# A change to a kernel

A Trainium2 kernel in raw Bass. Each change is traced through the code before it is run; then its result is given, and at the end why.

## The inputs

From the reference program:

~~~python
kernel_name = 'mk_conv_preact_d4_conv_nchw16_832dc0'
~~~

The reference program's inputs, by name, type and shape:

~~~text
x: float32 [8, 16, 512, 512]
L0_conv_w: float32 [16]
L0_conv_b: float32 [1]
L1_conv_w_real: float32 [16, 16, 3, 3]
L1_conv_w_imag: float32 [16, 16, 3, 3]
L1_conv_b_real: float32 [16]
L1_conv_b_imag: float32 [16]
L2_conv_weight_int8: float32 [16, 16, 3, 3]
L2_conv_scale_weight: float32 [16]
L2_conv_bias: float32 [16]
L3_conv_weight: float32 [16, 16, 3, 3]
~~~

## The kernel

This version passes the check below. Parts that the changes do not touch are left out, as marked.

~~~python
import concourse.bass as bass
from concourse import mybir
from contextlib import ExitStack
import numpy as np
C, H, W = 16, 512, 512
BANDS = 8
J = H // BANDS
P = 128
ITEMS = J + 1
HALF = W // 2
NE = HALF // 2 + 1
NO = HALF // 2
XH = NO + NE + 1
HB = BANDS // 2
# ... lines 15 to 28 left out
MAGIC = 1.5 * 2.0 ** 23
def halves(a):
    hi = a.astype(np.float16)
    return hi, (a - hi.astype(np.float64)).astype(np.float16)
def tables():
# ... lines 34 to 36 left out
    s2, c2 = p // C, p % C
    t["ident"] = np.eye(P, dtype=np.float32)
    t["gmean1"] = ((c1[:, None] // 2 == c1[None, :] // 2) / 16.0).astype(np.float32)
    t["gmean2"] = ((c2[:, None] // 2 == c2[None, :] // 2) / 16.0).astype(np.float32)
    t["perm"] = ((s1[:, None] == 0) & (c1[:, None] == c2[None, :])).astype(np.float32)
    t["bandmask"] = (s1[:, None] == np.arange(BANDS)[None, :]).astype(np.float32)
    phi = 2 * np.pi * (J * s1[:, None] + np.arange(J)[None, :]) / H
    t["trig"] = np.stack([np.ones_like(phi), np.cos(phi), np.sin(phi)], -1).astype(np.float32)
    sums = np.zeros((P, J, HB, C), np.float32)
    sums[p, :, 0:3, c1] = t["trig"]
    t["sumw"] = sums.reshape(P, J, HP)
    slot = s1 % HB
    t["gmean_dc"] = ((slot[:, None] == 0) & (c1[:, None] // 2 == c1[None, :] // 2)) * np.float32(0.5)
    source = np.array([0, 1, 2, -1, 0, -1, -1, -1])[s1]
    t["join"] = ((slot[:, None] == source[None, :]) & (c1[:, None] == c1[None, :])).astype(np.float32)
# ... lines 52 to 86 left out
    vm = np.zeros((P, 4, HB), np.float32)
# ... lines 88 to 98 left out
    back = np.zeros((ITEMS, P, P), np.float16)
    for j in range(J):
        f = kappa * np.cos(2 * np.pi * (J * np.arange(BANDS) + j) / H)
        g = kappa * np.sin(2 * np.pi * (J * np.arange(BANDS) + j) / H)
        (fh, fl), (gh, gl) = halves(f), halves(g)
        one = np.full(BANDS, kappa, np.float16)
        blk = np.stack([one, one, fh, fh, fl, gh, gh, gl])
        for c in range(C):
            back[j + 1, c::C, c::C] = blk
# ... lines 108 to 113 stand in the diff
    eng.wait_ge(sem, value)
    eng.sem_inc(passed, 1)
def program(nc, x, w0, b0, w1r, w1i, b1r, b1i, w2, sw2, b2, w3, out):
    f32, f16 = mybir.dt.float32, mybir.dt.float16
    ALU = mybir.AluOpType
    ACT = mybir.ActivationFunctionType
    AX = mybir.AxisListType.X
    B = x.shape[0]
    consts = {k: nc.inline_tensor(v, name="c_" + k).ap() for k, v in tables().items()}
    gscr = nc.dram_tensor("row_weights", (ITEMS, P, GW), f16, kind="Internal").ap()
    x2s = nc.dram_tensor("after_layer1", (B, H, C, W), f32, kind="Internal").ap()
    ctx = ExitStack()
    with ctx:
        def sb(name, shape, dt=f32, c=ctx):
            return c.enter_context(nc.sbuf_tensor(name, shape, dt))
        def ps(name, shape, c=ctx):
            return c.enter_context(nc.psum_tensor(name, shape, f32))
        def sem(name, c=ctx):
            return c.enter_context(nc.semaphore(name))
        X = sb("X", [P, J, 2, HALF])
        Xf = X[:, :, :, :].rearrange("p j a w -> p j (a w)")
# ... lines 135 to 138 left out
        passed = sem("passed")
# ... lines 140 to 146 left out
        with ExitStack() as p1:
# ... lines 148 to 155 left out
            fwd_0 = sb("fwd_0", [P, 1, 2, NO + 2], f16, p1)
            fwd_2 = sb("fwd_2", [P, 1, 2, NO + 2], f16, p1)
            fwd_odd = sb("fwd_odd", [P, 2, 2, NO], f16, p1)
            inv_even = sb("inv_even", [P, 2, 2, HALF], f16, p1)
            inv_odd = sb("inv_odd", [P, 2, 2, NO], f16, p1)
# ... lines 161 to 178 left out
            pM = ps("pM", [P, 4, W], p1)
            pP = ps("pP", [P, 2, W], p1)
# ... lines 181 to 191 left out
            def image_view(b):
                return x[b].rearrange("c (s j) w -> s c j w", s=BANDS)
# ... lines 194 to 206 left out
            def mixing_scales(link):
# ... lines 208 to 210 left out
                nc.vector.sem_inc(small_in, 1)
            def mixing_bias(link, small_n):
                nc.vector.wait_ge(small_out, small_n + 1)
                link(nc.vector.tensor_tensor(bias_y[:, :], bias0[:, :], pS[:, 2:3], ALU.subtract))
                nc.vector.sem_inc(mix_ready, 1)
# ... lines 216 to 218 left out
            def quarter(dst, left, j, r, c, start, stop):
                return nc.tensor.matmul(dst[c * HP:(c + 1) * HP], left, Xf[r * HP:(r + 1) * HP, j], start=start, stop=stop)
# ... lines 221 to 227 left out
            with ExitStack() as p0:
                trig = sb("trig", [P, J, 3], f32, p0)
                bandmask = sb("bandmask", [P, BANDS], f32, p0)
# ... lines 231 to 235 left out
                maskh = sb("maskh", [P, HB], f16, p0)
# ... lines 237 to 242 left out
                comph = sb("comph", [P, 2, 2, 2, 144], f16, p0)
                gbuf = sb("gbuf", [P, 3, 2, GW], f16, p0)
# ... lines 245 to 251 left out
                unused_0 = sb("unused_0", [P, 2 * W], mybir.dt.bfloat16, p0)
# ... lines 253 to 262 left out
                first = [(t, consts[n]) for n, t in (
                    ("trig", trig), ("half_band", half_band), ("edgemask", edgemask))]
                loads = [(t, consts[n]) for n, t in (
# ... lines 266 to 269 left out
                def spread_hi(k, c, s):
                    return nc.scalar.activation(
                        gbuf[:, k, :, 0:3 * GB].rearrange("p t (x s o) -> p t x s o", s=HB, o=C)[:, :, :, s],
                        comph[:, c, 0].rearrange("p t (x o) -> p t x o", o=C), ACT.Identity, scale=half_band[:, s:s + 1])
# ... lines 274 to 280 left out
                with nc.Block() as block:
                    @block.sync
                    def _(sp):
                        def repeated(dst, src, done):
                            flat = whole(dst) if len(dst.shape) == 2 else whole(dst).rearrange("p a b o -> p (a b o)")
                            sp.dma_start(flat, src.unsqueeze(0).broadcast_to([BANDS, C, flat.shape[1]])).then_inc(done, 16)
                        for src, dst in ((w1r, vr), (w1i, vi)):
                            repeated(dst, src, tables_in)
                        for dst, src in first:
                            sp.dma_start(whole(dst), src).then_inc(tables_in, 16)
                        pairs = gscr[1:J + 1].rearrange("(n t) p w -> n p t w", t=2)
                        for n in range(PAIRS):
# ... lines 293 to 295 left out
                            if n == 1:
                                repeated(mix0c, w0, setup_in)
                                for dst, src in ((bre, b1r), (bim, b1i)):
                                    sp.dma_start(whole(dst), src.rearrange("(c a) -> c a", a=1).unsqueeze(0).broadcast_to([BANDS, C, 1])).then_inc(setup_in, 16)
# ... lines 300 to 308 left out
                    n_tables = 16 * (len(first) + 2)
                    n_setup = 16 * (len(loads) + 1 + 3)
                    @block.scalar
                    def _(act):
                        def chunk(c):
                            act.dma_start(Xf[:, 4 * c:4 * c + 4], image_view(0)[:, :, 4 * c:4 * c + 4]).then_inc(image_in[c], 16)
                        def stream(p):
# ... lines 316 to 320 left out
                        for n in range(PAIRS):
# ... lines 322 to 328 left out
                            elif n >= PAIRS - 3:
                                stream(n - PAIRS + 3)
                        act.sem_inc(sum_x_done, 1)
                        act.sem_inc(sq_x_done, 1)
                        for p in range(PAIRS):
                            act.wait_ge(staged_0[p % 3], (p // 3 + 1) * 16)
                            act.wait_ge(sum_x_done, p + 1)
                            nc.scalar.activation(unused_0[:, :], stage_0[:, p % 3], ACT.Square,
                                                 accum_out=sq_x[:, p:p + 1]).then_inc(sq_x_done, 1)
                            act.wait_ge(sq_x_done, p + 2)
                            nc.scalar.activation(unused_0[:, :], stage_0[:, p % 3], ACT.Identity,
                                                 accum_out=sum_x[:, p:p + 1]).then_inc(sum_x_done, 1)
                            if p >= 1 and p + 2 < PAIRS:
                                stream(p + 2)
                        for c in range(J // 4):
                            act.wait_ge(image_in[c], 16)
                        for k in range(4):
                            act.sem_inc(loaded[k], 16 * (J // 4))
                    @block.vector
                    def _(dve):
                        for k in range(3):
                            dve.sem_inc(stored[k], 16)
# ... lines 351 to 366 left out
                        dve.sem_inc(masks_ready, 1)
                        flat = [v[:, :].rearrange("p a b o -> p (a b o)") for v in (base, wc, ws)]
                        def moments(j):
                            dve.wait_ge(image_in[j // 4], 16)
                            return nc.vector.bn_stats(stats_0[:, j], Xf[:, j])
# ... lines 372 to 396 left out
                        link(nc.vector.tensor_tensor(mix0[:, :].rearrange("p (s o) -> p s o", o=C),
                                                     mix0c[:, :].unsqueeze(1).broadcast_to([P, BANDS, C]),
# ... lines 399 to 409 left out
                        with dve.Fori(0, J // 4) as g:
                            for k in range(2):
# ... lines 412 to 414 left out
                                nc.vector.tensor_reduce(ymin[:, bass.ds(g * 2 + k, 1)], y, AX, ALU.min).then_inc(pair_free, 1)
# ... lines 416 to 429 left out
                        dve.sem_inc(edge_ready, 1)
                        links[0] = link.n
                    @block.tensor
                    def _(pe):
                        pe.sem_inc(pair_free, 1)
                        small(0, pS[:, 0:2], gmean1[:, :], mv[:, :])
                        small(1, pS[:, 2:3], mix0[:, :], rm[:, :])
                        for i in range(PAIRS):
                            if i > 1:
                                wait_alone(pe, pair_free, i, passed)
# ... lines 440 to 451 left out
            with ExitStack() as pm:
# ... lines 453 to 463 left out
                unused = sb("unused", [P, W], mybir.dt.bfloat16, pm)
# ... lines 465 to 498 left out
                def s_(n):
                    return sem(n, pm)
# ... lines 501 to 517 left out
                pads_ready = s_("pads_ready")
# ... lines 519 to 530 left out
                def _(sp):
                    for k in range(4):
                        sp.sem_inc(stored[k], 16)
                    def row_weights(b, u, k):
# ... lines 535 to 539 left out
                        sp.dma_start(back[:, k], consts["back"][u]).then_inc(gw_in[k], 16)
                    def store(b, j, k, n):
                        wait_alone(sp, stored[k], (b * (J // 4) + n + 1) * 16, passed)
                        sp.wait_ge(x2_ready, b * J + j + 1)
                        sp.dma_start(x2s[b].rearrange("(s j) c w -> j s c w", s=BANDS)[j], Xf[:, j]).then_inc(stored[k], 16)
                    def load(b, j, k, n, more):
                        wait_alone(sp, loaded[k], (b * (J // 4) + n) * 16, passed)
                        wait_alone(sp, tile_stats, (b - 1) * J + j + 1, passed)
                        wait_alone(sp, sq2_done, (b - 1) * J + j + 1 + 4, passed)
                        wait_alone(sp, stored[k], ((b - 1) * (J // 4) + n + 2) * 16, passed)
                        if more:
                            sp.dma_start(Xf[:, j], image_view(b)[:, :, j]).then_inc(loaded[k], 16)
                        else:
                            sp.dma_start(Xf[:, j], x2s[0].rearrange("(j s) c w -> (s c) j w", s=BANDS)[:, j]).then_inc(loaded[k], 16)
                    def stream(b, p, s):
                        wait_alone(sp, sum_x_done, (b - 1) * PAIRS + p, passed)
                        sp.dma_start(stage[:, s].rearrange("p (t w) -> p t w", t=2),
                                     image_view(b)[:, :, bass.ds(2 * p, 2)]).then_inc(staged[s], 16)
# ... lines 558 to 590 left out
                def _(pool):
                    nc.gpsimd.memset(dif[:, HALF:HALF + 1], 0.0)
                    nc.gpsimd.memset(zs[:, :, :], 0.0)
                    nc.gpsimd.memset(xh[:, :, :, :, :], 0.0).then_inc(pads_ready, 1)
                    pool.wait_ge(pads_ready, 1)
                    pool.sem_inc(dif_free, 1)
# ... lines 597 to 599 left out
                    def add_relu(b, j, k):
                        pool.wait_ge(leaky_done, b * J + j + 1)
                        nc.gpsimd.tensor_tensor(Xf[:, j], Xf[:, j], rl[:, k], ALU.add).then_inc(added_pool, 1)
# ... lines 603 to 638 left out
                def _(act):
# ... lines 640 to 646 left out
                    def squares(b, g, k):
                        act.wait_ge(added_pool, b * (J // 4 * 3) + g * 3 + BY_POOL[k] + 3)
                        act.wait_ge(sq_done, b * (J // 4 * 2) + g * 2 + k + 1)
                        nc.scalar.activation((unused, rhi)[k][:, :], Xf[:, g * 4 + k], ACT.Square, bias=shift[:, :],
                                             accum_out=sq1[:, k, bass.ds(g, 1)]).then_inc(sq_done, 1)
# ... lines 652 to 671 left out
                    def squares2(b, j, k):
                        act.wait_ge(x2_ready, b * J + j + 1)
                        act.wait_ge(sq2_done, b * J + j + 4)
                        nc.scalar.activation(unused[:, :], Xf[:, j], ACT.Square, bias=mean_1[:, 1:2],
                                             accum_out=sq2[:, bass.ds(j, 1)]).then_inc(sq2_done, 1)
                    def next_squares(b, p, s, n):
                        wait_alone(act, staged[s], ((b - 1) * (PAIRS // 2) + n + 1) * 16, passed)
                        wait_alone(act, sum_x_done, b * PAIRS + p + 1, passed)
                        nc.scalar.activation(unused_x[:, :], stage[:, s], ACT.Square,
                                             accum_out=sq_x[:, bass.ds(p, 1)]).then_inc(sq_x_done, 1)
                    def next_sums(b, p, s):
                        wait_alone(act, sq_x_done, b * PAIRS + p + 2, passed)
                        nc.scalar.activation(unused_x[:, :], stage[:, s], ACT.Identity,
                                             accum_out=sum_x[:, bass.ds(p, 1)]).then_inc(sum_x_done, 1)
# ... lines 686 to 714 left out
                    act.wait_ge(pads_ready, 1)
                    act.sem_inc(sq_done, 2)
                    act.sem_inc(added_pool, 3)
                    act.sem_inc(sq2_done, 4)
                    def image(b, more):
# ... lines 720 to 730 left out
                        nc.scalar.activation(es, pE, ACT.Identity, accum_out=rows[:, 0:1]).then_inc(rows_ready, 1)
# ... lines 732 to 745 left out
                    for b in range(max(B - 2, 0), B):
                        act.sem_inc(sum_x_done, PAIRS)
                        act.sem_inc(sq_x_done, PAIRS)
                        image(b, False)
                @block.tensor
                def _(pe):
                    pe.sem_inc(z_done, Z_CREDIT)
                    def next_pair(b, p):
                        for t in range(2):
                            wait_alone(pe, loaded[(2 * p + t) % 4], ((b + 1) * (J // 4) + p // 2 + 1) * 16, passed)
                        wait_alone(pe, pair_free, (b + 1) * PAIRS + p + 1, passed)
                        mix_pair(p, pE, pS)
                    def mix(b, j):
# ... lines 759 to 761 left out
                        elif k == 2:
                            wait_alone(pe, added_dve, b * (J // 4) + j // 4, passed)
                        else:
                            wait_alone(pe, leaky_done, b * J + j - 3, passed)
# ... lines 766 to 768 left out
                    def row_sums(b, j):
                        k = j % 4
                        if k == 2:
                            wait_alone(pe, added_dve, b * (J // 4) + j // 4 + 1, passed)
                        else:
                            wait_alone(pe, added_pool, b * (J // 4 * 3) + j // 4 * 3 + BY_POOL[k] + 3, passed)
# ... lines 775 to 781 left out
                    def step(b, i, k4, on):
# ... lines 783 to 830 left out
                        if on(3):
                            edge = isinstance(i, int) and i == 3
# ... lines 833 to 845 left out
                    pe.wait_ge(pads_ready, 1)
                    def image(b, last):
# ... lines 848 to 860 left out
                        for i in range(ITEMS + 3):
# ... lines 862 to 866 left out
                            if not last and i >= LAG and i % 2 == 0:
                                if i == LAG:
                                    wait_alone(pe, mix_ready, b + 2, passed)
# ... lines 870 to 882 left out
                def _(dve):
                    def pair_max(b, p):
# ... lines 885 to 887 left out
                        nc.vector.tensor_reduce(ymax[:, bass.ds(p, 1)], pair, AX, ALU.max)
                    def pair_min(b, p):
                        if b == B - 1:
                            return
                        nc.vector.tensor_reduce(ymin[:, bass.ds(p, 1)], pair, AX, ALU.min).then_inc(pair_free, 1)
# ... lines 893 to 895 left out
                    def x1_linear(b, g, k):
                        dve.wait_ge(y_done, b * J + g * 4 + k + 1)
                        nc.vector.scalar_tensor_tensor(out=Xf[:, g * 4 + k], in0=pM[:, k], scalar=lin0[:, :], in1=Xf[:, g * 4 + k],
                                                       op0=ALU.mult, op1=ALU.add).then_inc(lin_done, 1)
                    def x1_tile(b, g):
                        dve.wait_ge(leaky_done, b * J + g * 4 + 3)
                        nc.vector.tensor_tensor(Xf[:, g * 4 + 2], pM[:, 2], Xf[:, g * 4 + 2], ALU.add).then_inc(added_dve, 1)
                    def x1_moments(b, g):
                        dve.wait_ge(added_dve, b * (J // 4) + g + 1)
                        nc.vector.bn_stats(stats_1[:, g, 0], Xf[:, g * 4 + 2])
                        dve.wait_ge(added_pool, b * (J // 4 * 3) + g * 3 + 3 + 3)
                        nc.vector.bn_stats(stats_1[:, g, 1], Xf[:, g * 4 + 3]).then_inc(bn_done, 1)
                    def even_part(link, b, u, k):
                        if isinstance(u, int) and u == 0:
# ... lines 910 to 919 left out
                            link(nc.vector.tensor_tensor(Xf[:, 0], Xf[:, 0], biasrow[:, :], ALU.add))
                        else:
                            j = u - 1
                            dve.wait_ge(zo_ready, b * J + u)
                            nc.vector.scalar_tensor_tensor(out=X[:, j], in0=pZ[:, 0:HALF].unsqueeze(1).broadcast_to([P, 2, HALF]),
                                                           scalar=1.0 / (Y_SCALE * I_SCALE), in1=X[:, j], op0=ALU.mult, op1=ALU.add,
                                                           accum_out=sum2[:, bass.ds(j, 1)]).then_inc(z_free, 1)
# ... lines 927 to 929 left out
                    def step(link, b, i, k, on, p=None):
                        o = (k + 1) % 2
                        q = b * ITEMS
                        whole_tile = on(5) and not (isinstance(i, int) and i == 5)
# ... lines 934 to 940 left out
                        if whole_tile:
                            j = i - 6
                            dve.wait_ge(x2_ready, b * J + j + 1)
                            nc.vector.tensor_reduce(tmax[:, bass.ds(j, 1)], Xf[:, j], AX, ALU.max)
                        if on(1):
                            dve.wait_ge(xh_hi, q + i)
                            scale = (EDGE_XH_SCALE / F_SCALE if isinstance(i, int) and i == 1
# ... lines 948 to 953 left out
                        if whole_tile:
                            nc.vector.tensor_reduce(tmin[:, bass.ds(j, 1)], Xf[:, j], AX, ALU.min).then_inc(tile_stats, 1)
# ... lines 956 to 963 left out
                    dve.wait_ge(pads_ready, 1)
                    N_IMAGE = 59
                    for b in range(B):
# ... lines 967 to 972 left out
                        link(nc.vector.tensor_reduce(ext_row[:, :], pS[0:2, 0:P].rearrange("p (s c) -> p c s", s=BANDS), AX, ALU.max))
                        nc.vector.tensor_copy(ext_rows[:, :].rearrange("p (s c) -> p s c", s=BANDS),
                                              ext_row[:, :].unsqueeze(1).broadcast_to([2, BANDS, C])).then_inc(small_in, 1)
# ... lines 976 to 994 left out
                        dve.sem_inc(scale0_ready, 1)
# ... lines 996 to 1004 left out
                        wait_alone(dve, bn_done, (b + 1) * (J // 4), passed)
# ... lines 1006 to 1010 left out
                        wait_alone(dve, sq_done, (b + 1) * (J // 4 * 2) + 2, passed)
# ... lines 1012 to 1029 left out
                        dve.sem_inc(norm1_ready, 1)
                        for i in range(LAG + 1):
                            step(link, b, i, i % 2, lambda n, i=i: 0 <= i - n < ITEMS)
                            if i == 2:
                                wait_alone(dve, sum_x_done, (b + 1) * PAIRS + 1, passed)
                                link(nc.vector.tensor_reduce(mv[:, 0:1], sum_x[:, :], AX, ALU.add))
                                wait_alone(dve, sq_x_done, (b + 1) * PAIRS + 1, passed)
# ... lines 1037 to 1048 left out
                        dve.sem_inc(passed, 1)
# ... lines 1050 to 1055 left out
                        wait_alone(dve, tile_stats, (b + 1) * J, passed)
# ... lines 1057 to 1059 left out
                        wait_alone(dve, sq2_done, (b + 1) * J + 4, passed)
# ... lines 1061 to 1070 left out
                        nc.vector.tensor_copy(saved[:, b, 1:2], rstd[:, :])
                        link(nc.vector.tensor_tensor(saved[:, b, 2:3], lk[:, 0:1], rstd[:, :], ALU.mult))
                        for p in range(PAIRS - 3, PAIRS):
                            pair_max(b, p)
                            pair_min(b, p)
# ... lines 1076 to 1084 stand in the diff
            ones = sb("ones", [1, P], f32, p2)
            half_pow = sb("half_pow2", [P, 1], f32, p2)
            taps2 = sb("taps2", [P, 3, P], f16, p2)
            halo2 = sb("halo2", [96, P], f16, p2)
            taps3 = sb("taps3", [P, 3, 2, P], f16, p2)
            halo3 = sb("halo3", [HALO3, 3, P], f16, p2)
            bias2 = sb("bias2", [P, 1], f32, p2)
            wscale2 = sb("wscale2", [P, 1], f32, p2)
            oscale2 = sb("oscale2", [P, 1], f32, p2)
            per_chan = sb("per_chan", [P, B, 3], f32, p2)
            qscale = sb("qscale", [P, B], f32, p2)
            qbias = sb("qbias", [P, B], f32, p2)
# ... lines 1097 to 1099 left out
            pS = ps("pS2", [P, W], p2)
            with ExitStack() as p0:
                w2c = sb("w2c", [P, 3, 3, C], f32, p0)
                w3c = sb("w3c", [P, 3, 3, C], f32, p0)
                tapmask = sb("tapmask", [P, 3, BANDS], f32, p0)
# ... lines 1105 to 1108 left out
                hs3h = sb("hs3h", [HALO3, 3, P], f16, p0)
# ... lines 1110 to 1115 left out
                with nc.Block() as block:
                    @block.sync
                    def _(sp):
                        n = 0
                        def load(dst, src):
                            nonlocal n
                            n += 16
                            sp.dma_start(dst, src).then_inc(done, 16)
                        done = taps_in
                        load(perm[:, :], consts["perm"])
                        load(wscale2[:, :], sw2.rearrange("(c a) -> c a", a=1).unsqueeze(0).broadcast_to([BANDS, C, 1]))
                        load(tapmask[:, :, :], consts["tapmask"])
                        for dst, src in ((w2c, w2), (w3c, w3)):
                            load(dst[:, :].rearrange("p b a o -> p (b a o)"),
                                 src.rearrange("c b a o -> c (b a o)").unsqueeze(0).broadcast_to([BANDS, C, 144]))
# ... lines 1131 to 1133 left out
                        load(hs2[0:3 * C, 0:C], w2[:, :, 0])
                        load(hs2[3 * C:6 * C, P - C:P], w2[:, :, 2])
                        for d in range(3):
                            load(hs3[0:3 * C, d, 0:C], w3[:, d, 0].unsqueeze(1).broadcast_to([C, 3, C]))
                            load(hs3[3 * C:6 * C, d, P - C:P], w3[:, d, 2].unsqueeze(1).broadcast_to([C, 3, C]))
                        load(hs3[6 * C:HALO3, 1], b2.rearrange("(a n) -> a n", a=1).unsqueeze(1).broadcast_to([2, BANDS, C]))
                        load(bias2[:, :], b2.rearrange("(c a) -> c a", a=1).unsqueeze(0).broadcast_to([BANDS, C, 1]))
                        load(gmean2[:, :], consts["gmean2"])
                        load(hi_rows[:, :], consts["hi_rows"])
# ... lines 1143 to 1146 left out
                    def _(dve):
# ... lines 1148 to 1152 left out
                        dve.sem_inc(zeroed, 1)
                        link(nc.vector.tensor_reduce(amax[:, 0:1], saved[:, :, 2], AX, ALU.max))
                        dve.sem_inc(to_pe, 1)
# ... lines 1156 to 1158 left out
                        dve.sem_inc(to_pe, 1)
# ... lines 1160 to 1162 left out
                        dve.sem_inc(to_pe, 1)
                        dve.wait_ge(taps_in, n_taps)
                        def over_taps(w, a):
                            return w[:, :, a].unsqueeze(2).broadcast_to([P, 3, BANDS, C])
                        def over_columns(a):
                            return tapmask[:, a].unsqueeze(1).unsqueeze(3).broadcast_to([P, 3, BANDS, C])
# ... lines 1169 to 1181 left out
                        link(nc.vector.tensor_tensor(oscale2[:, :], wscale2[:, :], qstep[:, 0:1], ALU.mult))
                        link(nc.vector.tensor_copy(per_chan[:, :, :].rearrange("p b n -> p (b n)"), pS[:, 384:384 + 3 * B]))
                        link(nc.vector.tensor_scalar(qscale[:, :], per_chan[:, :, 1], qstep[:, 1:2], None, ALU.mult))
                        link(nc.vector.scalar_tensor_tensor(out=qbias[:, :], in0=per_chan[:, :, 0], scalar=-1.0, in1=qscale[:, :],
# ... lines 1186 to 1196 left out
                    def _(pe):
                        pe.wait_ge(to_pe, 1)
                        nc.tensor.matmul(pS[0:1, 0:P], amax[:, 0:1], ident[:, :], start=True, stop=True).then_inc(from_pe, 1)
                        pe.wait_ge(to_pe, 2)
                        nc.tensor.matmul(pS[:, 256:257], ones[:, :], arow[:, 1:2], start=True, stop=True).then_inc(from_pe, 1)
                        pe.wait_ge(to_pe, 3)
                        pe.wait_ge(taps_in, n_taps)
# ... lines 1204 to 1222 stand in the diff
                rstd = sb("rstd2", [P, 1], f32, pm)
                rs3 = sb("rs3", [P, 1], f32, pm)
# ... lines 1225 to 1230 stand in the diff
                ones_ready = s_("ones2_ready")
                scaled_ready, clipped, q_ready, conv2_done, x3_ready, sq3_done = (
                    s_("scaled_ready"), s_("clipped"), s_("q_ready"), s_("conv2_done"), s_("x3_ready"), s_("sq3_done"))
                qhalo_in = [s_(f"qhalo_in{k}") for k in range(4)]
                stats_in, stats_out, var_ready, rstd_done, norm3_ready = (
                    s_("stats2_in"), s_("stats2_out"), s_("var2_ready"), s_("rstd2_done"), s_("norm3_ready"))
                xn_ready, pads3_ready, hi_ready, lo_ready, conv3_done, x4_ready = (
                    s_("xn3_ready"), s_("pads3_ready"), s_("hi3_ready"), s_("lo3_ready"), s_("conv3_done"), s_("x4_ready"))
# ... lines 1239 to 1248 stand in the diff
                    for t in range(first, 24):
                        step(t, t % RING, t // RING)
                    with engine.Fori(3, J // RING) as g:
                        for k in range(RING):
                            step(g * RING + k, k, g)
                    for t in range(J, TURNS):
                        step(t, t % RING, t // RING)
# ... lines 1256 to 1263 stand in the diff
                        return t[:, slot:slot + 2].rearrange("p s w -> p (s w)")[:, 0:n]
                    def halos2(b, u, k):
                        w = u - 1
# ... lines 1267 to 1277 stand in the diff
                    def rows(p0, slot):
                        return xs[p0:p0 + C, :, slot:slot + 2].rearrange("c h s w -> c h (s w)")
                    def halos3(b, t, k):
                        src = (k - 1) % RING
                        sp.wait_ge(lo_ready, b * ITEMS + t)
                        sp.wait_ge(hi_ready, b * ITEMS + t)
                        if isinstance(t, int) and t == 1:
                            sp.dma_start(xhalo[0:3 * C, 1], xs[P - C:P, :, 1]).then_inc(xhalo_in[0], 16)
                            return
                        past = (k - 3) % RING
                        sp.dma_start(two(xhalo[3 * C:6 * C], past, 2 * W + 4), rows(0, src)).then_inc(xhalo_in[past // 2], 16)
                        if isinstance(t, int) and t == 3:
                            sp.dma_start(wrap[:, :], xs[0:C, :, 2]).then_inc(wrap_in, 16)
                        if isinstance(t, int) and t == J + 1:
                            sp.dma_start(xhalo[0:3 * C, 0], xs[P - C:P, :, 0]).then_inc(xhalo_in[0], 16)
                            sp.wait_ge(wrap_in, (b + 1) * 16)
                            sp.dma_start(xhalo[3 * C:6 * C, 0], wrap[:, :]).then_inc(xhalo_in[0], 16)
                        else:
                            sp.dma_start(two(xhalo[0:3 * C], src, 2 * W + 4), rows(P - C, src)).then_inc(xhalo_in[src // 2], 16)
# ... lines 1297 to 1313 stand in the diff
                        with sp.Fori(0, B - 1) as b:
# ... lines 1315 to 1325 stand in the diff
                    pool.wait_ge(ones_ready, 1)
                    def circular(b, i, k):
                        pool.wait_ge(xn_ready, b * ITEMS + i + 1)
                        nc.gpsimd.tensor_tensor(xn[:, k, 0:1], xn[:, k, W:W + 1], one_col[:, :], ALU.mult)
                        nc.gpsimd.tensor_tensor(xn[:, k, W + 1:W + 2], xn[:, k, 1:2], one_col[:, :],
                                                ALU.mult).then_inc(pads3_ready, 1)
                    with pool.Fori(0, B) as b:
                        pool.wait_ge(var_ready, b + 1)
                        nc.gpsimd.tensor_tensor(rstd[:, :], var[:, 1:2], half_pow[:, :], ALU.pow).then_inc(rstd_done, 1)
                        circular(b, 0, 0)
                        with pool.Fori(0, J // RING) as g:
                            for k in range(RING):
# ... lines 1338 to 1354 stand in the diff
                            wait_alone(act, lo_ready, b * ITEMS + i - 1, passed)
                        tile = J - 1 if isinstance(i, int) and i == 0 else i - 1
                        nc.scalar.activation(xn[:, k % 2, 1:W + 1], Xf[:, tile], ACT.Identity, bias=bs3[:, :],
                                             scale=rs3[:, :]).then_inc(xn_ready, 1)
                    def high(b, i, k):
                        act.wait_ge(pads3_ready, b * ITEMS + i + 1)
# ... lines 1361 to 1385 stand in the diff
                    turns(act, both(-1, False, True), DELAY)
                    if B > 1:
                        with act.Fori(0, B - 1) as b:
                            act.wait_ge(norm3_ready, b + 1)
# ... lines 1390 to 1393 left out
                def _(pe):
                    pe.sem_inc(conv2_done, CONV2_CREDIT)
                    def conv2(b, w, k, g):
                        slot = (k - 1) % RING
                        m = slot // 2
                        fixed = 16 if m == 0 or isinstance(w, int) and w >= J - 2 else 0
                        done = w // RING if isinstance(w, int) else g - 3 + (k + 7) // 8
                        pe.wait_ge(qhalo_in[m], b * (32 * (J // RING) + (16 if m in (0, 3) else 0)) + 32 * (done + 1) + fixed)
                        pe.wait_ge(q_ready, b * J + w + 1)
                        if not (isinstance(w, int) and w < 4):
                            pe.wait_ge(x3_ready, b * J + w - 3)
                        for d in range(3):
                            nc.tensor.matmul(pC2[:, slot % 4], taps2[:, d], q[:, k, d:d + W], start=d == 0, stop=False)
                        nc.tensor.matmul(pC2[:, slot % 4], halo2[:, :], qhalo[:, slot, 0:W], start=False, stop=True).then_inc(conv2_done, 1)
                    def conv3(b, v, k, g):
                        slot, own, bank = (k + 2) % RING, (k + 3) % RING, pC3[:, k % 2]
                        m = slot // 2
                        done = v // RING if isinstance(v, int) else g + (k - 6) // 8
                        pe.wait_ge(xhalo_in[m], 32 * (b * (9 if m == 0 else 8) + done + 1))
                        pe.wait_ge(lo_ready, b * ITEMS + v + 1)
                        if not (isinstance(v, int) and v < 3):
                            pe.wait_ge(x4_ready, b * J + v - 2)
# ... lines 1416 to 1418 left out
                        for d in range(3):
                            mm = nc.tensor.matmul(bank, halo3[:, d], xhalo[:, slot, d:d + W], start=False, stop=d == 2)
                        mm.then_inc(conv3_done, 1)
                    def stats(b):
                        pe.wait_ge(stats_in, b + 1)
                        nc.tensor.matmul(pS[:, 0:2], gmean2[:, :], mv[:, :], start=True, stop=True).then_inc(stats_out, 1)
                    def both(b, c3, c2):
# ... lines 1426 to 1432 stand in the diff
                    pe.wait_ge(pads_ready, PADS2)
                    turns(pe, both(-1, False, True), DELAY)
                    pe.wait_ge(ones_ready, 1)
                    stats(0)
# ... lines 1437 to 1439 left out
                            stats(b + 1)
                    turns(pe, both(B - 1, True, False), 0)
                @block.vector
                def _(dve):
# ... lines 1444 to 1483 stand in the diff
                        wait_alone(dve, x3_ready, (b + 1) * J, passed)
                        link(nc.vector.tensor_reduce(mv[:, 0:1], sum3[:, :], AX, ALU.add))
                        wait_alone(dve, sq3_done, (b + 1) * J + 2, passed)
                        link(nc.vector.tensor_reduce(mv[:, 1:2], sq3[:, :], AX, ALU.add))
                        link(nc.vector.scalar_tensor_tensor(out=mv[:, 0:1], in0=mv[:, 0:1], scalar=1.0 / (J * W), in1=bias2[:, :],
# ... lines 1489 to 1495 left out
                        nc.vector.tensor_tensor(gm[:, 0:1], gm[:, 0:1], bias2[:, :], ALU.subtract)
# ... lines 1497 to 1500 left out
                        dve.sem_inc(norm3_ready, 1)
                        assert link.n == N_IMAGE, link.n
                    dve.wait_ge(pads_ready, PADS2)
                    turns(dve, both(-1, False, True), DELAY)
# ... lines 1505 to 1543 left out
~~~

## The check

Each version is built for the chip and then run in the instruction-level simulator with its race detector on. The run must end, and the outputs must be finite and agree with the reference within bounds. A version can fail by a data race, a semaphore race, a deadlock, NaN or inf, wrong values, a read of memory that it has not written, or a refusal by the build. The simulator fills memory that was never written with NaN and refuses most reads of bytes that still belong to an earlier tile.

## Change 1, to the kernel above

~~~diff
--- before.py
+++ after.py
@@ -108,6 +108,7 @@
     t["back"] = back
     e = np.concatenate([np.arange(6 * C) % 3, [0, 2]])
     t["hi_rows"] = np.stack([e < 2, e == 2], 1).astype(np.float32)
+    t["zero"] = np.zeros((3 * C, W), np.float16)
     t["tapmask"] = np.stack([(s2[:, None] == np.arange(BANDS)[None, :] + a - 1) for a in range(3)], 1).astype(np.float32)
     return t
 def wait_alone(eng, sem, value, passed):
@@ -1076,9 +1077,10 @@
                         assert link.n == N_IMAGE, link.n
                     links[0] += B * N_IMAGE
         RING = 8
-        DELAY = 12
+        DELAY = 6
+        AHEAD = 12
         HALO3 = 6 * C + 2
-        PADS2 = 3
+        PADS2 = 2
         with ExitStack() as p2:
             gmean2 = sb("gmean2", [P, P], f32, p2)
             perm = sb("perm", [P, P], f32, p2)
@@ -1204,19 +1206,17 @@
                         nc.tensor.matmul(pS[:, 384:384 + 3 * B], perm[:, :], saved[:, :, :].rearrange("p b n -> p (b n)"),
                                          start=True, stop=True).then_inc(from_pe, 1)
             with ExitStack() as pm:
-                scaled = sb("scaled", [P, 4, W], f32, pm)
-                unused = sb("unused2", [P, 2, W], mybir.dt.bfloat16, pm)
+                scaled = sb("scaled", [P, 2, W], f32, pm)
+                stream = sb("stream", [P, RING, W], f32, pm)
                 sum3 = sb("sum3", [P, J], f32, pm)
                 sq3 = sb("sq3", [P, J], f32, pm)
                 q = sb("q", [P, RING, W + 2], f16, pm)
                 qhalo = sb("qhalo", [6 * C, RING, W + 2], f16, pm)
-                zero = sb("zero", [3 * C, W], f16, pm)
                 one_col = sb("one_col", [P, 1], f32, pm)
                 xn = sb("xn3", [P, 2, W + 2], f32, pm)
                 xs = sb("xs3", [P, 3, RING, W + 2], f16, pm)
                 xhalo = sb("xhalo", [HALO3, RING, W + 2], f16, pm)
                 wrap = sb("wrap", [3 * C, W + 2], f16, pm)
-                result = sb("result", [P, 4, W], f32, pm)
                 mv = sb("mv2", [P, 2], f32, pm)
                 gm = sb("gm2", [P, 2], f32, pm)
                 var = sb("var2", [P, 2], f32, pm)
@@ -1225,6 +1225,7 @@
                 bs3 = sb("bs3", [P, 1], f32, pm)
                 pC2 = ps("pC2", [P, 4, W], pm)
                 pC3 = ps("pC3", [P, 2, W], pm)
+                unused = ps("unused2", [P, W], pm)
                 def s_(n):
                     return sem(n, pm)
                 pads_ready = s_("pads2_ready")
@@ -1239,10 +1240,13 @@
                 xhalo_in = [s_(f"xhalo_in{k}") for k in range(4)]
                 wrap_in = s_("wrap_in")
                 out_stored = [s_(f"out_stored{k}") for k in range(4)]
-                loaded2 = [s_(f"loaded2_{k}") for k in range(2)]
+                loaded2 = [s_(f"loaded2_{k}") for k in range(RING)]
                 CONV2_CREDIT = RING - 1
                 OUT_SCALE3 = 1.0 / (X_SCALE * W_SCALE)
                 TURNS = DELAY + J + 7
+                def second(k, g):
+                    n = k + AHEAD - DELAY
+                    return n % RING, g + n // RING
                 def live(n, lo, hi):
                     return not isinstance(n, int) or lo <= n < hi
                 def turns(engine, step, first):
@@ -1256,8 +1260,6 @@
                 block = pm.enter_context(nc.Block())
                 @block.sync
                 def _(sp):
-                    for k in range(4):
-                        sp.sem_inc(out_stored[k], 16)
                     def taps(rows, n):
                         return bass.AP(tensor=rows.tensor, offset=rows.offset, ap=[[RING * (W + 2), C], [1, 3], [1, n]])
                     def two(t, slot, n):
@@ -1267,11 +1269,11 @@
                         here, past = (k + 4) % RING, (k + 2) % RING
                         sp.wait_ge(q_ready, b * J + (J if isinstance(u, int) and u == J else u + 1))
                         if isinstance(u, int) and u == 0:
-                            sp.dma_start(qhalo[0:3 * C, 0, 0:W], zero[:, :]).then_inc(qhalo_in[0], 16)
+                            sp.dma_start(qhalo[0:3 * C, 0, 0:W], consts["zero"]).then_inc(qhalo_in[0], 16)
                             sp.dma_start(qhalo[0:3 * C, 1, 0:W], taps(q[P - C:P, 1, 0:W], W)).then_inc(qhalo_in[0], 16)
                         elif isinstance(u, int) and u == J:
                             sp.dma_start(qhalo[3 * C:6 * C, RING - 2, 0:W], taps(q[0:C, 0, 0:W], W)).then_inc(qhalo_in[3], 16)
-                            sp.dma_start(qhalo[3 * C:6 * C, RING - 1, 0:W], zero[:, :]).then_inc(qhalo_in[3], 16)
+                            sp.dma_start(qhalo[3 * C:6 * C, RING - 1, 0:W], consts["zero"]).then_inc(qhalo_in[3], 16)
                         else:
                             sp.dma_start(two(qhalo[3 * C:6 * C], past, 2 * W + 2), taps(q[0:C, here, 0:W], 2 * W + 2)).then_inc(qhalo_in[past // 2], 16)
                             sp.dma_start(two(qhalo[0:3 * C], here, 2 * W + 2), taps(q[P - C:P, here, 0:W], 2 * W + 2)).then_inc(qhalo_in[here // 2], 16)
@@ -1297,17 +1299,22 @@
                     def store(b, v, k):
                         tile, slot = v - 1, (k - 9) % 4
                         sp.wait_ge(x4_ready, b * J + v)
-                        sp.dma_start(out[b].rearrange("c (j s) w -> j s c w", s=BANDS)[tile], result[:, slot]).then_inc(out_stored[slot], 16)
-                    for k in range(2):
-                        sp.sem_inc(loaded2[k], 16 * (J // 4))
+                        sp.dma_start(out[b].rearrange("c (j s) w -> j s c w", s=BANDS)[tile], Xf[:, tile]).then_inc(out_stored[slot], 16)
+                    def load(b, w, k):
+                        slot = (k - 2) % RING
+                        wait_alone(sp, x3_ready, b * J + w - 7, passed)
+                        sp.dma_start(stream[:, slot], x2s[b].rearrange("(j s) c w -> (s c) j w", s=BANDS)[:, w]).then_inc(loaded2[slot], 16)
                     def both(b, c3, c2):
                         def step(t, k, g):
+                            k2, g2 = second(k, g)
                             if c2 and k % 2 == 0 and live(t, DELAY, DELAY + J + 1):
-                                halos2(b + 1, t - DELAY, k)
+                                halos2(b + 1, t - DELAY, k2)
                             if c3 and k % 2 == 1 and live(t, 1, J + 2):
                                 halos3(b, t, k)
                             if c3 and live(t, 9, J + 9):
                                 store(b, t - 8, k)
+                            if c3 and c2 and live(t, DELAY - 2, DELAY - 2 + J):
+                                load(b + 1, t - DELAY + 2, k2)
                         return step
                     turns(sp, both(-1, False, True), DELAY)
                     if B > 1:
@@ -1315,11 +1322,10 @@
                             turns(sp, both(b, True, True), 0)
                     turns(sp, both(B - 1, True, False), 0)
                     for k in range(4):
-                        sp.wait_ge(out_stored[k], (B * (J // 4) + 1) * 16)
+                        sp.wait_ge(out_stored[k], B * (J // 4) * 16)
                 @block.gpsimd
                 def _(pool):
                     nc.gpsimd.memset(q[:, :, 0:W + 2:W + 1], 0.0).then_inc(pads_ready, 1)
-                    nc.gpsimd.memset(zero[:, :], 0.0).then_inc(pads_ready, 1)
                     nc.gpsimd.memset(one_col[:, :], 1.0).then_inc(pads_ready, 1)
                     pool.wait_ge(pads_ready, PADS2)
                     nc.gpsimd.memset(xhalo[6 * C:HALO3], X_SCALE).then_inc(ones_ready, 1)
@@ -1338,17 +1344,19 @@
                                 circular(b, g * RING + k + 1, (k + 1) % 2)
                 @block.scalar
                 def _(act):
-                    def scale2(b, w, k, g):
-                        if k % 2 == 0:
-                            wait_alone(act, loaded2[k % 4 // 2], (b * (J // 4) + 2 * g - 3 + k // 4 + 1) * 16, passed)
-                        if not (isinstance(w, int) and w < 4):
-                            wait_alone(act, q_ready, b * J + w - 3, passed)
-                        nc.scalar.activation(scaled[:, k % 4], Xf[:, w], ACT.Identity, bias=qbias[:, bass.ds(b, 1)],
+                    def scale2(b, w, k, g, first):
+                        slot = (k + 4) % RING
+                        if not first:
+                            n = w // RING if isinstance(w, int) else g - 2 + (k + 4) // RING
+                            wait_alone(act, loaded2[slot], ((b - 1) * (J // RING) + n + 1) * 16, passed)
+                        if not (isinstance(w, int) and w < 2):
+                            wait_alone(act, q_ready, b * J + w - 1, passed)
+                        nc.scalar.activation(scaled[:, k % 2], Xf[:, w] if first else stream[:, slot], ACT.Identity, bias=qbias[:, bass.ds(b, 1)],
                                              scale=qscale[:, bass.ds(b, 1)]).then_inc(scaled_ready, 1)
                     def square3(b, j, k):
-                        act.wait_ge(sq3_done, b * J + j + 1)
+                        act.wait_ge(sq3_done, b * J + j + 2)
                         act.wait_ge(x3_ready, b * J + j + 1)
-                        nc.scalar.activation(unused[:, k % 2], Xf[:, j], ACT.Square, bias=bias2[:, :],
+                        nc.scalar.activation(unused[:, :], Xf[:, j], ACT.Square, bias=bias2[:, :],
                                              accum_out=sq3[:, bass.ds(j, 1)]).then_inc(sq3_done, 1)
                     def normal(b, i, k):
                         if not (isinstance(i, int) and i < 2):
@@ -1361,25 +1369,18 @@
                         if not (isinstance(i, int) and i < RING):
                             act.wait_ge(conv3_done, b * J + i - (RING - 1))
                         nc.scalar.activation(xs[:, 0:3:2, k], xn[:, (k - 1) % 2].unsqueeze(1).broadcast_to([P, 2, W + 2]), ACT.Copy).then_inc(hi_ready, 1)
-                    def load(b, w, k, g):
-                        slot = (k - 10) % 4 // 2
-                        wait_alone(act, x4_ready, (b - 1) * J + w + 2, passed)
-                        wait_alone(act, loaded2[slot], (b * (J // 4) + 2 * g - 3 + (k + 2) // 4) * 16, passed)
-                        act.dma_start(Xf[:, bass.ds(w, 2)],
-                                     x2s[b].rearrange("(j s) c w -> (s c) j w", s=BANDS)[:, bass.ds(w, 2)]).then_inc(loaded2[slot], 16)
                     def both(b, c3, c2):
                         def step(t, k, g):
                             u = t - DELAY
+                            k2, g2 = second(k, g)
                             if c2 and live(u, 0, J):
-                                scale2(b + 1, u, k, g)
+                                scale2(b + 1, u, k2, g2, not c3)
                             if c3 and live(t, 1, ITEMS + 1):
                                 high(b, t - 1, k)
                             if c3 and live(t, 0, ITEMS):
                                 normal(b, t, k)
-                            if c3 and c2 and k % 2 == 0 and live(t, 10, J + 10):
-                                load(b + 1, t - 10, k, g)
                             if c2 and live(u, 7, J + 7):
-                                square3(b + 1, u - 7, k)
+                                square3(b + 1, u - 7, k2)
                         return step
                     act.wait_ge(pads_ready, PADS2)
                     act.sem_inc(sq3_done, 2)
@@ -1426,7 +1427,7 @@
                         def step(t, k, g):
                             w, v = t - DELAY - 5, t - 6
                             if c2 and live(w, 0, J):
-                                conv2(b + 1, w, k, g)
+                                conv2(b + 1, w, *second(k, g))
                             if c3 and live(v, 1, J + 1):
                                 conv3(b, v, k, g)
                         return step
@@ -1444,40 +1445,43 @@
                     N_IMAGE = 7
                     def clip(b, w, k):
                         dve.wait_ge(scaled_ready, b * J + w + 1)
-                        nc.vector.tensor_scalar(scaled[:, k % 4], scaled[:, k % 4], 127.0, -127.0, ALU.min, ALU.max).then_inc(clipped, 1)
+                        nc.vector.tensor_scalar(scaled[:, k % 2], scaled[:, k % 2], 127.0, -127.0, ALU.min, ALU.max).then_inc(clipped, 1)
                     def quant(b, w, k):
                         dve.wait_ge(clipped, b * J + w + 1)
                         dve.wait_ge(conv2_done, b * J + w + 1)
-                        nc.vector.tensor_scalar(q[:, (k + 5) % RING, 1:W + 1], scaled[:, k % 4], MAGIC, -MAGIC, ALU.add,
+                        nc.vector.tensor_scalar(q[:, (k + 5) % RING, 1:W + 1], scaled[:, k % 2], MAGIC, -MAGIC, ALU.add,
                                                 ALU.add).then_inc(q_ready, 1)
-                    def update(b, w, k):
+                    def update(b, w, k, g, first):
                         dve.wait_ge(conv2_done, b * J + w + 1 + CONV2_CREDIT)
-                        nc.vector.scalar_tensor_tensor(out=Xf[:, w], in0=pC2[:, (k - 2) % 4], scalar=oscale2[:, :], in1=Xf[:, w],
+                        if not first:
+                            n = w // 4 if isinstance(w, int) else 2 * g - 5 + (k + 2) // 4
+                            dve.wait_ge(out_stored[(k - 2) % 4], ((b - 1) * (J // 4) + n + 1) * 16)
+                        nc.vector.scalar_tensor_tensor(out=Xf[:, w], in0=pC2[:, (k - 2) % 4], scalar=oscale2[:, :],
+                                                       in1=Xf[:, w] if first else stream[:, (k - 2) % RING],
                                                        op0=ALU.mult, op1=ALU.add,
                                                        accum_out=sum3[:, bass.ds(w, 1)]).then_inc(x3_ready, 1)
                     def low(b, i, k):
                         dve.wait_ge(hi_ready, b * ITEMS + i + 1)
                         nc.vector.tensor_tensor(xs[:, 1, k], xn[:, (k - 1) % 2], xs[:, 0, k], ALU.subtract).then_inc(lo_ready, 1)
-                    def finish(b, v, k, g):
-                        tile, slot = v - 1, k % 4
+                    def finish(b, v, k):
+                        tile = v - 1
                         dve.wait_ge(conv3_done, b * J + v)
-                        n = tile // 4 if isinstance(tile, int) else 2 * g - 2 + k // 4
-                        dve.wait_ge(out_stored[slot], (b * (J // 4) + n + 1) * 16)
-                        nc.vector.scalar_tensor_tensor(out=result[:, slot], in0=pC3[:, (k - 1) % 2], scalar=OUT_SCALE3,
+                        nc.vector.scalar_tensor_tensor(out=Xf[:, tile], in0=pC3[:, (k - 1) % 2], scalar=OUT_SCALE3,
                                                        in1=Xf[:, tile], op0=ALU.mult, op1=ALU.add).then_inc(x4_ready, 1)
                     def both(b, c3, c2):
                         def step(t, k, g):
                             u, v = t - DELAY, t - 7
+                            k2, g2 = second(k, g)
                             if c3 and live(v, 1, J + 1):
-                                finish(b, v, k, g)
+                                finish(b, v, k)
                             if c2 and live(u, 6, J + 6):
-                                update(b + 1, u - 6, k)
+                                update(b + 1, u - 6, k2, g2, not c3)
                             if c2 and live(u, 0, J):
-                                clip(b + 1, u, k)
+                                clip(b + 1, u, k2)
                             if c3 and live(t, 1, ITEMS + 1):
                                 low(b, t - 1, k)
                             if c2 and live(u, 0, J):
-                                quant(b + 1, u, k)
+                                quant(b + 1, u, k2)
                         return step
                     def stats(b):
                         link = Chain(links[0] + b * N_IMAGE)
~~~

### Trace

1. The diff in order.
   - A `zero` table goes into DRAM. DELAY 12→6, AHEAD=12, PADS2 3→2.
   - `scaled` goes from 4 to 2 slots. `stream` (8 slots) is added. `zero` and `result` go. `unused` moves to PSUM.
   - `loaded2` becomes 8 semaphores, and `second(k, g)` is added.
   - The credit on `out_stored` goes. The zero DMAs read DRAM.
   - `store` reads `Xf`. `load` moves to sync.
   - `scale2`, `square3`, `conv2`, `clip`, `quant`, `update` and `finish` get new indices and waits.

2. Indices. `second` gives t2 = t+6 in (k2, g2), so u = t−6 = t2−12.
   - `scale2`: slot (k2+4)%8 = u%8 and n = g2−2+(k2+4)//8 = u//8.
   - `update`: w = t2−18, slot (k2−2)%8 = w%8, n = 2·g2−5+(k2+2)//4 = w//4.
   - `load`: w = t−4 = t2−10, slot (k2−2)%8 = w%8.
   - `store`: tile t−9, slot (k−9)%4.
   - The dynamic range t = 24..63 keeps every `live` true (u 18..57, load 20..59). TURNS = 77 covers `square3` up to t = 76. The indices hold.

3. Space. PSUM: `pS2` 1 bank, `pC2` 4, `pC3` 2, `unused2` 1, eight in all. ScalarE may write fp32 to PSUM.
   - SBUF: 15360 bytes are removed (4096+2048+1024+8192) and 16384 added, so growth is 1024.
   - Printed large tiles: X 131072, phase tiles about 75476, p2 weights about 4864, ident 512, near 211924 of about 212,800. Small tiles sit in left-out lines, so the exact total cannot be formed. No overflow is shown.

4. Pads. Two memsets remain (`q`, `one_col`), each incrementing `pads_ready`, which matches PADS2 = 2. The `zero` source is [48, 512] f16, the shape of `qhalo[0:3*C, 0, 0:W]`. Closed.

5. Is `scaled` with two slots overwritten early? `scale2(w)` waits for q_ready ≥ bJ+w−1, so quant(w−2), the last reader of that slot, is done. `square3` waits for sq3_done ≥ bJ+j+2 with credit 2, so each waits for its predecessor before reusing `unused`. Both close.

6. Who writes `stream` before the first read? Load w issues at t = w+4, and `scale2(w)` at t = w+6 waits on `loaded2[w%8]`. Image 0 takes `first=True` and reads Xf. `update` follows through scaled_ready, clipped, q_ready and conv2_done. Slot reuse: load w waits for x3_ready ≥ bJ+w−7, so update(w−8) has finished. That also keeps two loads off one `loaded2` semaphore. Closed.

7. Does sync deadlock in `load`? At step t it needs update(t−12), which needs conv2(t−12), whose halo DMAs were issued by step t−10, and store(t−12), issued at step t−3. DVE's finish of tile t−8 needs conv3 from PE step t−1, fed by halos3 up to step t−1. No cycle appears.

8. Can `update` of the next image overwrite a tile still being stored? It waits for `out_stored[w%4]` ≥ ((b−1)·16+w//4+1)·16. The old `finish` waited for the store of tile−4 before tile could be stored, so one DMA at a time used each semaphore. That wait is removed. Is store w+4 now able to be in flight while the wait for store w stands?

9. Middle trip, w = 20. DVE step 32 runs finish of tile 24 and then update(20). Store 24 issues at sync step 33. At sync step 32, load(28) waits for x3_ready ≥ bJ+21, which is update(20) done, hence its wait met. Store 24 issues afterwards. Closed here. First trip: update(0) at t = 12, load(8) at step 12 waits for it, and store 4 is at step 13. Closed as well.

10. Last trips. `load` is live for t = 4..67 only, so it guards updates up to w = 55.
    - t = 68: halos2 with u = 62 waits for quant(62), which DVE runs after update(56). Store 60 at step 69 is ordered.
    - t = 70: halos2 with u = 64 waits for quant(63), DVE step 69, after update(57). Store 61 at step 70 comes after it. Ordered.
    - t = 71: halos2 is even-only and ends at 70, halos3 ended at t = 65, and load ended at 67. Store 62 waits only for x4_ready ≥ bJ+63.

11. DVE step 70 begins with finish(v = 63), tile 62, which makes x4_ready bJ+63. Only afterwards does it run update(58), waiting for out_stored[2] at the 15th multiple of 16 of that image. Store 58 (sync step 67) is the 15th store on slot 2 and store 62 (step 71) is the 16th. Store 62 can therefore issue while store 58 is unfinished and the wait stands.

12. Does another wait order store 58 before store 62? finish(62) needs conv3_done, and conv3 waits on xhalo, lo_ready and x4_ready. update(57) waits for out_stored[1], another semaphore. None names out_stored[2]. The Trainium skill's DMA page says completion is not FIFO per issuing engine, and that two DMAs in flight on one semaphore can fill an earlier wait with the later one's increments. Update(58) may then write Xf[58] while store 58 reads it. The same holds for 59 and 63 on slot 3: store 63 at step 72 against update(59) at DVE step 71.

13. The final wait for B·16·16 per slot is a full total, so it is sound. The fault needs a pass with both c3 and c2, which exists for B > 1. The code's loops and stream path are built for that.

14. Ranking: indices, slot reuse, PSUM and progress close. The unguarded tail, with two stores sharing `out_stored[2]` and `out_stored[3]` during a wait, is the fault that remains. It would be met as a wait that different increments can satisfy, with the overwrite of Xf[58] as its consequence. The near-full SBUF is a smaller doubt. The forecast is a semaphore race.

Verdict before the run: it fails with a semaphore race (chance of passing: 27 in 100).

### Result

The version failed with a semaphore race.

~~~text
SemaphoreRace: SP (I-26824) increments semaphore 228:out_stored2 from 240 to 256 and is not ordered after DVE (I-31939)'s wait for it >= 240, which can be met by SP (I-26773) (incremented it to 240) and also by this update: on hardware the wait may pass after either.
~~~

## Trying a fix

Steps 11 and 12 found this fault. I-31939 is update(58)'s wait for `out_stored2` >= 240, I-26773 store 58, and I-26824 store 62, which raises 240 to 256. Each store must wait for its slot's previous store. That also orders stores 59 and 63.

~~~diff
--- before.py
+++ after.py
@@ -1297,6 +1297,8 @@
                         else:
                             sp.dma_start(two(xhalo[0:3 * C], src, 2 * W + 4), rows(P - C, src)).then_inc(xhalo_in[src // 2], 16)
-                    def store(b, v, k):
+                    def store(b, v, k, g):
                         tile, slot = v - 1, (k - 9) % 4
+                        n = 2 * g - 3 + (k + 3) // 4
+                        wait_alone(sp, out_stored[slot], (b * (J // 4) + n) * 16, passed)
                         sp.wait_ge(x4_ready, b * J + v)
                         sp.dma_start(out[b].rearrange("c (j s) w -> j s c w", s=BANDS)[tile], Xf[:, tile]).then_inc(out_stored[slot], 16)
@@ -1313,5 +1315,5 @@
                                 halos3(b, t, k)
                             if c3 and live(t, 9, J + 9):
-                                store(b, t - 8, k)
+                                store(b, t - 8, k, g)
                             if c3 and c2 and live(t, DELAY - 2, DELAY - 2 + J):
                                 load(b + 1, t - DELAY + 2, k2)
~~~

For tile 8g+k-9, n equals tile//4, the earlier stores of that slot in the image. Tiles 0, 3, 4 and 7 give 0, 0, 1 and 1. The increments of store 62 then follow those of store 58, which the wait counts. Sync waits only for a DMA already issued, so no new cycle appears. The first wait is for 0, as elsewhere. Risks are extra register expressions on sync and a hidden fault after this point, such as wrong values. Chance of passing: 82 in 100.

The patched version passed the check.

The run confirms that the fault is gone and that the check finds none behind it; the patched version was not run on a chip. The patch cures it. Sync now waits at each store for the earlier stores of its slot, also in the last image, where no `update` follows. "must wait" is too strong: ordering store 62 after the wait of `update(58)` would also do. "as elsewhere" guesses at left-out lines.

## Why change 1 failed

For a wait for at least a count on a semaphore that DMAs raise, a DMA's increment that it did not count must be ordered after the wait or after the increments that it counted. The Trainium skill's DMA page warns of two DMAs in flight on one semaphore, where the later one's increments can fill the earlier wait.

Before change 1, `finish` kept two stores of one slot apart with `dve.wait_ge(out_stored[slot], ...)`. On a chip, `update` could overwrite `Xf[:, 58]` while store 58 reads it (not run).

The trace in hindsight. Steps 10 and 11 decided it: the guard of `load` ends at turn 67, that of `halos2` at turn 70, and store 62 follows at turn 71. Step 7 has one false number: "halo DMAs were issued by step t−10". `conv2(t−12)` needs its lower halo from `halos2(w + 2)` when w is even, issued at step w+8 = t−4 (t−5 when w is odd). That is still before step t, so no cycle follows. Step 3 left the SBUF total open because of left-out lines, and the result shows that the kernel built. Step 12's slot 3 pair, store 63 against `update(59)`, has the same fault by the code; the wait in `store` of the patched version covers both.

To carry over. When a change removes a wait that kept successive DMAs on one semaphore apart, check at every turn of the loop, and above all at the last ones, where other guards have stopped issuing, whether the next DMA can start before the previous one has completed and while a wait for the previous one is pending.
